# A change to a kernel

A Trainium2 kernel in raw Bass. Each change is traced through the code before it is run; then its result is given, and at the end why.

## The inputs

From the reference program:

~~~python
kernel_name = 'mk_prb_d1_jaxref_r8_94a32c'
~~~

The reference program's inputs, by name, type and shape:

~~~text
L0_attn_x: float32 [4, 1024, 128]
L0_attn_Wq: float32 [128, 128]
L0_attn_Wk: float32 [128, 64]
L0_attn_Wv: float32 [128, 64]
L0_attn_memory: float32 [64, 64]
L0_attn_memory_norm: float32 [64]
L0_attn_memory_weight: float32 [1]
L0_ffn_gw1: float32 [32, 128]
L0_ffn_gb1: float32 [32]
L0_ffn_gw2: float32 [8, 32]
L0_ffn_gb2: float32 [8]
L0_ffn_qWm: float32 [128, 128]
L0_ffn_qU: float32 [8, 128, 16]
L0_ffn_qS: float32 [8, 16]
L0_ffn_qV: float32 [8, 16, 128]
L0_ffn_qb: float32 [128]
L0_ffn_kWm: float32 [128, 128]
L0_ffn_kU: float32 [8, 128, 16]
L0_ffn_kS: float32 [8, 16]
L0_ffn_kV: float32 [8, 16, 128]
L0_ffn_kb: float32 [128]
L0_ffn_vWm: float32 [128, 128]
L0_ffn_vU: float32 [8, 128, 16]
L0_ffn_vS: float32 [8, 16]
L0_ffn_vV: float32 [8, 16, 128]
L0_ffn_vb: float32 [128]
L0_ffn_oWm: float32 [128, 128]
L0_ffn_oU: float32 [8, 128, 16]
L0_ffn_oS: float32 [8, 16]
L0_ffn_oV: float32 [8, 16, 128]
L0_ffn_ob: float32 [128]
~~~

## The kernel

This version passes the check below. Parts that the changes do not touch are left out, as marked.

~~~python
import concourse.bass as bass
from concourse import mybir
from contextlib import ExitStack
FP32 = mybir.dt.float32
BF16 = mybir.dt.bfloat16
ALU = mybir.AluOpType
ACT = mybir.ActivationFunctionType
AX = mybir.AxisListType
def attention_mix_kernel(nc, x, w_attn, w_main, u_t, v_er, s_er, b_qkv, b_o, g_w1, g_b1, g_w2, g_b2,
                         mem_aug, mem_w, ident_in, before_in, out):
    B, S, D = x.shape
    E = g_w2.shape[1]
    GH = g_w1.shape[1]
    HD = 8
    NH = D // HD
    T = S // 128
    J = 4
    HG = NH // J
    RG = 2 * HG
    RU = 2 * RG
    NG = B * RG
    NU = 2 * NG
    HQ = S // 2
    ST = HQ // 128
    GC = J * HD
    MW = D // 2 + 1
    SCALE = float(HD) ** -0.5
    EPS = 1e-5
    PARTS = 3
# ... lines 30 to 35 stand in the diff
    SHIFTS = 8
    JOB = 16 * PARTS
    q_parts = nc.dram_tensor("q_parts", (NG, J, PARTS, HD, S), BF16, kind="Internal").ap()
    k_parts = nc.dram_tensor("k_parts", (NG, J, PARTS, HD, S), BF16, kind="Internal").ap()
    ctx = ExitStack()
    with ctx:
        def sb(name, shape, dt=FP32):
            return ctx.enter_context(nc.sbuf_tensor(name, shape, dt))
        def sem(name):
            return ctx.enter_context(nc.semaphore(name))
# ... lines 46 to 59 left out
        ident = sb("ident", [128, 128])
        before = sb("before", [1, E, E])
# ... lines 62 to 90 left out
        mem_inv = sb("mem_inv", [128, 2, ST, 2])
        v_all = sb("v_all", [128, 2 * RG, T, J, HD])
        v_now = sb("v_now", [128, 2, T, J, 32])
        exp_q = sb("exp_q", [128, 2, 2, S], BF16)
        exp_k = sb("exp_k", [128, 2, 2, S], BF16)
# ... lines 96 to 103 stand in the diff
        ctx_all = sb("ctx_all", [128, 2 * RU, ST, GC])
        ctx_b = elu_t[:, :].rearrange("p (t d) -> p t d", t=T)
        ctx_t = sb("ctx_t", [128, S])
        mixed = sb("mixed", [128, T, D])
        psum = ctx.enter_context(nc.psum_tensor("psum", [128, 8 * 512], FP32))
        def bank(n, k=1):
            return psum[:, n * 512:(n + k) * 512]
        def slot(n):
            return bank(3 + 2 * (n % 2), 2)
        pv_bank = bank(7)
# ... lines 114 to 156 left out
        shift_loaded = sem("shift_loaded")
        v_staged = sem("v_staged")
        scores_ready = sem("scores_ready")
        exp_done = sem("exp_done")
        pv_done = sem("pv_done")
        pv_evac = sem("pv_evac")
        ring_full = sem("ring_full")
        ring_free = sem("ring_free")
        maxima_turned = sem("maxima_turned")
# ... lines 166 to 172 stand in the diff
        ct_evac = sem("ct_evac")
        moe_ready = sem("moe_ready")
        mix_ready = sem("mix_ready")
        x_mixed = sem("x_mixed")
        out_summed = sem("out_summed")
        out_stored = sem("out_stored")
        last_stored = sem("last_stored")
        ACT_TAKES = 14
        GATE_STEPS = 12
        TAKE = {"x": 1, "q": 3, "k": 5, "v": 7}
        def take(name, part):
# ... lines 184 to 192 stand in the diff
            return 0 <= s < LAST
        def has_pv(s):
            return 0 <= s - 1 < LAST
        def turns_heads(u):
# ... lines 197 to 211 stand in the diff
        D_ROW = {3: ("out", 0), 4: ("hidden", 0), 5: ("logits", 0), 7: ("gates", 0), 8: ("weights", 0),
                 10: ("memory", 0), 11: ("memory", 1)}
        OF_OUTPUT = ("turn", "out", "share", "gather", "mix", "store")
# ... lines 215 to 217 left out
        def placed(table, u):
            if 0 <= u < NU and u % RU in table:
                name, part = table[u % RU]
                r = row_of(name, u // RU)
# ... lines 222 to 227 stand in the diff
                  (5, 7): [[("gate", 2)], [("gate", 3)]], (6, 0): [[("gate", 4)], [("gate", 5)]],
                  (6, 1): [[("gate", 6)], [("gate", 7)]], (6, 2): [[("gate", 8)], [("gate", 9)]],
                  (6, 4): [[("gate", 10)], [("gate", 11)]], (6, 5): [[("gate", 12)], [("gate", 13)]],
                  (7, 1): [[("elu", 0)], []], (7, 4): [[("elu", 1)], []],
                  (7, 7): [[("ug", 0), ("ug", 1)], [("ug", 2), ("ug", 3)]]}
        SCALAR = {(6, 0): [("gate exp", 0)], (6, 1): [("neg", 0)], (6, 2): [("neg", 1)], (6, 3): [("tanh", 0)],
                  (6, 4): [("tanh", 1)], (6, 6): [("exp", 0)], (6, 7): [("exp", 1)]}
        POOL = {(0, 5): [("gather", 0)], (1, 7): [("mix", 0)], (4, 0): [("store", 0)], (5, 7): [("split", 0)],
                (7, 7): [("split", 1)], (12, 0): [("memory", 0)], (12, 3): [("split", 2)], (13, 7): [("split", 3)]}
        T_FIRST = {-13: [("hidden", 0, bank(7))], -12: [("logits", 0, bank(7))], -10: [("memory", 0, bank(0, 2))],
                   -8: [("memory", 1, bank(0, 2))], -5: [("gates", 0, bank(2))], -3: [("weights", 0, bank(7))],
                   -2: [("q", 2, bank(0)), ("q", 3, bank(1))],
                   -1: [("k", 2, bank(2)), ("k", 3, bank(7)), ("v", 2, bank(0)), ("v", 3, bank(1))]}
        V_FIRST = {-13: [[("hidden", 0)], []], -12: [[("logits", 0)], [("gate", 2)]],
                   -11: [[("gate", 3)], [("gate", 4)]], -10: [[("memory", 0), ("gate", 5)], [("gate", 6)]],
                   -9: [[("gate", 7)], [("gate", 8)]], -8: [[("memory", 1), ("gate", 9)], [("gate", 10)]],
                   -7: [[("gate", 11)], [("gate", 12)]], -6: [[("gate", 13)], []], -5: [[("gates", 0)], []],
                   -4: [[("ug", 0), ("ug", 1), ("ug", 2), ("ug", 3)], []], -3: [[("weights", 0)], []]}
        def load_rows(eng, dst, at0, parts, runs, done):
            for block, count, part in runs:
                at = at0 + HD * block
                eng.dma_start(dst[at:at + HD * count, :, :],
                              parts[HD * part:HD * (part + count)]).then_inc(done, 16)
        def load_exp(eng, dst, slot_no, parts, group, runs):
            for h in range(2):
                rows = parts[group].rearrange("(p h) c d s -> h (c d) p s", h=2)[h]
                load_rows(eng, dst[:, slot_no, :, :], 64 * h, rows, runs, exp_loaded)
# ... lines 255 to 261 left out
        def store_parts(eng, k, b, done):
            for c, part in enumerate((part_hi[:, k, :], part_mid[:, k % 2, :], part_lo[:, k % 2, :])):
                dst, at = ((q_parts, c), (k_parts, PARTS - 1 - c))[k % 2]
                first = b * RG + (k // 2) * HG
                eng.dma_start(dst[first:first + HG, :, at, :, :].rearrange("g j d s -> (g j) d s"),
# ... lines 267 to 273 left out
        def _(sp):
# ... lines 275 to 284 left out
            load_exp(sp, exp_q, 0, q_parts, 0, Q_RUNS)
            load_exp(sp, exp_k, 0, k_parts, 0, K_RUNS)
            load_max(sp, 1)
# ... lines 288 to 300 stand in the diff
                    sp.wait_ge(scores_ready, J * 2 * T * g + 1)
                    load_exp(sp, exp_q, (g + 1) % 2, q_parts, g + 1, Q_RUNS)
                    load_exp(sp, exp_k, (g + 1) % 2, k_parts, g + 1, K_RUNS)
# ... lines 304 to 312 left out
            for h in range(2):
                sp.wait_ge(out_summed, B + h)
                sp.dma_start(out[B - 1, h * HQ:(h + 1) * HQ].rearrange("(t p) d -> p t d", p=128),
                             mixed[:, h * ST:(h + 1) * ST, :]).then_inc(last_stored, 16)
            sp.wait_ge(last_stored, 32)
            sp.wait_ge(out_stored, 16 * (B - 1))
        @block.gpsimd
        def _(pool):
# ... lines 321 to 329 left out
            for h in range(2):
                pool.memset(exp_k[64 * h + 32:64 * h + 64, :, :, :].bitcast(FP32), TWO_ONES).then_inc(exp_init, 1)
# ... lines 332 to 334 left out
            pool.memset(v_now[:, :, :, :, HD:HD + 1], 1.0).then_inc(init_done, 1)
            pool.wait_ge(init_done, 2)
            def stage_v(g):
# ... lines 338 to 341 left out
                pool.tensor_copy(v_now[:, g % 2, :, :, 0:HD], v_all[:, g % (2 * RG), :, :, :]).then_inc(v_staged, 1)
            def split(k, b):
# ... lines 344 to 354 left out
                pool.tensor_tensor(rest[:, :], full[:, k, :], part_hi[:, k, :], ALU.subtract)
                pool.tensor_tensor(part_mid[:, k % 2, :], full[:, k, :], part_hi[:, k, :],
                                   ALU.subtract).then_inc(split_step, 1)
                pool.wait_ge(split_step, n + 2)
                pool.tensor_tensor(part_lo[:, k % 2, :], rest[:, :], part_mid[:, k % 2, :],
                                   ALU.subtract).then_inc(split_step, 1)
                pool.wait_ge(split_step, n + 3)
                store_parts(pool, k, b, q_or_k)
            def add_memory(b):
# ... lines 364 to 366 left out
                pool.tensor_tensor(am, am, ob_row[:, :].unsqueeze(1).to_broadcast([128, T, D]),
# ... lines 368 to 371 left out
            def gather(o, groups):
                for hg in groups:
                    pool.wait_ge(heads_taken, o * RU + RU // 2 + 2 * hg + 2)
                    pool.wait_ge(elu_ready, min(o + 2, B))
                    done = pool.tensor_copy(
                        ctx_b[:, :, hg * GC:(hg + 1) * GC].rearrange("p (h t) c -> p h t c", h=2),
                        ctx_all[:, (o % 2) * RU + RU // 2 + 2 * hg:(o % 2) * RU + RU // 2 + 2 * hg + 2, :, :])
                    if hg == groups[-1]:
                        done.then_inc(ctx_gathered, 1)
            def mix(o):
                pool.wait_ge(mix_ready, o + 1)
                pool.wait_ge(x_step, o * 2 + 2)
                pool.tensor_tensor(mixed[:, :, :], mixed[:, :, :], x_all[:, o * T:(o + 1) * T, :],
                                   ALU.add).then_inc(x_mixed, 1)
# ... lines 386 to 399 stand in the diff
                    r = row_of(name, b)
                    if r is None:
                        continue
                    if name == "gather":
                        gather(r, range(HG))
                    elif name == "mix":
                        mix(r)
                    elif name == "store":
                        store_out(r)
                    elif name == "split":
                        split(part, r)
                    elif name == "memory":
# ... lines 412 to 417 stand in the diff
            act.dma_start(w_a[:, :, :], w_attn).then_inc(w_first, 16)
            for dst, src in WEIGHTS:
                act.dma_start(dst, src).then_inc(w_loaded, 16)
            act.wait_ge(w_loaded, 16 * len(WEIGHTS))
            nc.scalar.activation(mw[:, 1:2], mw[:, 0:1], ACT.Exp, scale=-1.0).then_inc(gate_exp, 1)
            def empty(name, part, b, src):
                n = take(name, part)
                half = slice((part % 2) * HQ, (part % 2 + 1) * HQ)
                branch = part // 2
                if n == 3 and b > 0:
                    act.wait_ge(q_stored, b * (2 * JOB) - JOB)
                    act.wait_ge(k_stored, b * (2 * JOB) - JOB)
                    act.wait_ge(elu_ready, b)
                act.wait_ge(to_act, b * ACT_TAKES + n)
                if name == "x":
                    nc.scalar.activation(xnt[:, half], src, ACT.Identity,
                                         accum_out=pooled[:, part:part + 1]).then_inc(act_took, 1)
                elif name == "v":
                    tiles = slice((part % 2) * ST, (part % 2 + 1) * ST)
                    first = (b % 2) * RG + branch * HG
                    heads = v_all[:, first:first + HG, tiles, :, :].rearrange("p g t j d -> p t g (j d)")
                    nc.scalar.activation(heads, src.rearrange("p (t g c) -> p t g c", t=ST, g=HG),
                                         ACT.Identity).then_inc(act_took, 1)
                else:
                    k = 2 * branch + (name == "k")
                    off = bias[:, k % 2:k % 2 + 1] if branch else 0.0
                    nc.scalar.activation(full[:, k, half], src, ACT.Identity, bias=off).then_inc(act_took, 1)
            def round_hi(name, part):
                k = int(name == "k")
                half = slice(part * HQ, (part + 1) * HQ)
                act.wait_ge(act_took, take(name, part))
                done = nc.scalar.activation(part_hi[:, k, half], full[:, k, half], ACT.Identity)
                if part:
                    done.then_inc(hi_ready, 1)
            def prepare(name, part, b):
                half = slice(part * HQ, (part + 1) * HQ)
                if name == "gate exp":
                    act.wait_ge(gate_step, b * GATE_STEPS + 2)
                    nc.scalar.activation(gate_e[:, :], logits[:, :], ACT.Exp,
                                         bias=gate_s[:, 0:1]).then_inc(gate_exp, 1)
                elif name == "neg":
                    act.wait_ge(act_took, b * ACT_TAKES + take("q", 1))
                    nc.scalar.activation(elu_a[:, half], full[:, 0, half], ACT.Relu, scale=-1.0).then_inc(neg_ready, 1)
                elif name == "tanh":
                    act.wait_ge(neg_ready, b * 2 + (part + 1))
                    nc.scalar.activation(elu_t[:, half], elu_a[:, half], ACT.Tanh, scale=-0.5)
                elif name == "exp":
                    if b > 0:
                        act.wait_ge(x_step, b * 2)
                    nc.scalar.activation(elu_e[:, half], elu_a[:, half], ACT.Exp, scale=-1.0).then_inc(tanh_ready, 1)
            def empty_turned(h, o, src):
# ... lines 469 to 474 stand in the diff
            for n, name in enumerate(("x", "q", "k")):
                for h in range(2):
                    empty(name, h, 0, bank(2 + 2 * n + h))
                    if n:
                        round_hi(name, h)
            for name in ("neg", "tanh", "exp"):
                for h in range(2):
                    prepare(name, h, 0)
            for h in range(2):
                empty("v", h, 0, bank(h))
            for s in range(FIRST, 0):
                if s == -11:
                    prepare("gate exp", 0, 0)
# ... lines 488 to 513 stand in the diff
            first = (o % 2) * RU + RU // 2 + 2 * hg
            nc.scalar.activation(ctx_b[:, :, hg * GC:(hg + 1) * GC].rearrange("p (h t) c -> p h t c", h=2),
                                 ctx_all[:, first:first + 2, :, :], ACT.Identity).then_inc(ctx_gathered, 1)
            for h in range(2):
                empty_turned(h, o, bank(h))
        @block.tensor
        def _(pe):
            def taken(name, part, b):
                if name in TAKE:
                    pe.wait_ge(act_took, b * ACT_TAKES + take(name, part))
                elif name == "turn":
                    pe.wait_ge(ct_evac, b * 2 + part + 1)
                elif name == "hidden":
                    pe.wait_ge(hidden_ready, b + 1)
                elif name == "logits":
                    pe.wait_ge(gate_step, b * GATE_STEPS + 1)
                elif name == "gates":
                    pe.wait_ge(scale_taken, b + 1)
                elif name == "memory":
                    pe.wait_ge(memory_taken, b * 2 + part + 1)
                elif name == "weights":
                    pe.wait_ge(weights_ready, b + 1)
                elif name == "out":
                    pe.wait_ge(out_summed, b + 1)
            def prepare(name, part, b, dst):
                h, branch = part % 2, part // 2
                if name == "x":
                    pe.wait_ge(xn_ready, b * 2 + (h + 1))
                    for t in range(ST):
                        last = nc.tensor.transpose(dst[:, t * 128:(t + 1) * 128], xn[:, h * ST + t, :], ident[:, :])
                    last.then_inc(to_act, 1)
                elif name in ("q", "k"):
# ... lines 546 to 549 left out
                    nc.tensor.matmul(dst, w, xnt[:, h * HQ:(h + 1) * HQ], start=True, stop=True).then_inc(to_act, 1)
                elif name == "v":
                    w = (w_now if branch else w_a)[:, 2, :]
                    for t in range(ST):
                        rows = slice((h * ST + t) * 128, (h * ST + t + 1) * 128)
                        last = nc.tensor.matmul(dst[:, t * D:(t + 1) * D], xnt[:, rows], w, start=True, stop=True)
                    last.then_inc(to_act, 1)
                elif name == "hidden":
# ... lines 558 to 561 left out
                    for half in range(2):
                        last = nc.tensor.matmul(dst[0:GH, 0:1], gw1[:, :], pooled[:, half:half + 1],
                                                start=(half == 0), stop=(half == 1))
                    last.then_inc(hidden_full, 1)
# ... lines 566 to 569 left out
                elif name == "gates":
                    pe.wait_ge(gates_ready, b + 1)
                    nc.tensor.matmul(dst[:, 192:193], gate_rep[:, :, :].rearrange("b e r -> b (e r)"),
                                     ident[0:1, 0:1], start=True, stop=True).then_inc(gates_full, 1)
                elif name == "memory":
# ... lines 575 to 577 left out
                    for t in range(ST):
                        rows = slice((part * ST + t) * 128, (part * ST + t + 1) * 128)
                        last = nc.tensor.matmul(dst[:, 256 * t:256 * t + 2 * MW], elu_a[:, rows], mem_sb[:, :],
                                                start=True, stop=True)
                    last.then_inc(memory_full, 1)
                elif name == "weights":
                    pe.wait_ge(ug_ready, b + 1)
                    for w in range(4):
                        last = nc.tensor.matmul(dst[:, w * D:(w + 1) * D], v_sb[:, w, :], ug[:, w, :],
                                                start=True, stop=True)
                    last.then_inc(weights_full, 1)
                elif name == "turn":
                    pe.wait_ge(ctx_gathered, b + 1 + (b == B - 1))
                    for t in range(ST):
                        last = nc.tensor.transpose(dst[:, t * 128:(t + 1) * 128], ctx_b[:, h * ST + t, :],
                                                   ident[:, :])
                    last.then_inc(ct_ready, 1)
            def out_half(h, o, dst):
                pe.wait_ge(ct_evac, o * 2 + (h + 1))
                for t in range(ST):
                    rows = slice((h * ST + t) * 128, (h * ST + t + 1) * 128)
# ... lines 599 to 625 stand in the diff
                                          max_k[64 * c:64 * c + KR, mg % 2, 2 * p + h, :], start=True, stop=True)
                mm.then_inc(ring_full, 1)
# ... lines 628 to 646 stand in the diff
                u, t = q // T, q % T
                pe.wait_ge(exp_done, J * (q + 1))
                if t == 0:
                    if u >= 1:
                        pe.wait_ge(pv_evac, u)
                    if u % 2 == 0:
                        pe.wait_ge(v_staged, u // 2 + 1)
                for j in range(J):
# ... lines 655 to 672 stand in the diff
                for h in range(2):
                    prepare(name, h, 0, bank((2 + 2 * n + h) % 8))
            pe.wait_ge(act_took, 8)
            for s in range(FIRST, END):
                u, kt = s // T, s % T
                if s < 0:
                    for name, part, dst in T_FIRST.get(s, ()):
# ... lines 680 to 685 stand in the diff
                        elif (name, part) == ("k", 3):
                            taken("weights", 0, 0)
                        elif name == "v":
                            taken("q", part, 0)
                        prepare(name, part, 0, dst)
                if s == 0:
# ... lines 692 to 703 stand in the diff
                    scores(s, 2)
                if has_pv(s):
# ... lines 706 to 722 stand in the diff
                out_half(h, B - 1, bank(5 + h)).then_inc(moe_ready, 1)
        @block.vector
        def _(dve):
            def variance(part, k):
                for t in range(part.start, part.stop):
                    last = nc.vector.bn_stats(bn_st[:, t, :], x_all[:, t, :])
                last.then_inc(ln_step, 1)
                dve.wait_ge(ln_step, 5 * k + 1)
                for t in range(part.start, part.stop):
                    last = nc.vector.bn_aggr(bn_mv[:, t, :], bn_st[:, t, :])
                last.then_inc(ln_step, 1)
                dve.wait_ge(ln_step, 5 * k + 2)
                nc.vector.tensor_scalar(rstd[:, 1, part], bn_mv[:, part, 1], EPS, None, ALU.add).then_inc(pow_in, 1)
            def inverse_root(part, k):
                first, var, tmp = (rstd[:, i, part] for i in range(3))
                dve.wait_ge(pow_out, k + 1)
                nc.vector.tensor_tensor(tmp, first, first, ALU.mult).then_inc(ln_step, 1)
                dve.wait_ge(ln_step, 5 * k + 3)
                nc.vector.tensor_tensor(tmp, tmp, var, ALU.mult).then_inc(ln_step, 1)
                dve.wait_ge(ln_step, 5 * k + 4)
                nc.vector.tensor_scalar(tmp, tmp, -0.5, 1.5, ALU.mult, ALU.add).then_inc(ln_step, 1)
                dve.wait_ge(ln_step, 5 * k + 5)
                nc.vector.tensor_tensor(first, first, tmp, ALU.mult).then_inc(ln_done, 1)
                dve.wait_ge(ln_done, k + 1)
            def normalise(j, b):
                for t in (2 * j, 2 * j + 1):
                    at = b * T + t
                    last = nc.vector.tensor_scalar(xn[:, t, :], x_all[:, at, :], bn_mv[:, at, 0:1],
                                                   rstd[:, 0, at:at + 1], ALU.subtract, ALU.mult)
                if j % 2:
                    last.then_inc(xn_ready, 1)
# ... lines 754 to 759 left out
            for k in range(2):
# ... lines 761 to 763 left out
                nc.vector.tensor_tensor(first_rest, full[:, k, :], part_hi[:, k, :],
                                        ALU.subtract).then_inc(first_step, 1)
# ... lines 766 to 768 left out
                nc.vector.tensor_tensor(part_lo[:, k, :], first_rest, part_mid[:, k, :],
                                        ALU.subtract).then_inc(first_split, 1)
# ... lines 771 to 773 left out
            nc.vector.tensor_scalar(gw1[:, :], gw1[:, :], 1.0 / S, None, ALU.mult).then_inc(w_scaled, 1)
# ... lines 775 to 777 left out
            nc.vector.reciprocal(mw[:, 2:3], mw[:, 1:2]).then_inc(w_scaled, 1)
            dve.wait_ge(w_scaled, 3)
            nc.vector.tensor_scalar(mw[:, 3:4], mw[:, 2:3], -1.0, 1.0, ALU.mult, ALU.add).then_inc(w_scaled, 1)
            dve.wait_ge(w_scaled, 4)
            weighted = mem_sb[:, :].rearrange("p (a c) -> p a c", a=2)[:, :, 0:MW - 1]
            nc.vector.tensor_scalar(weighted, weighted, mw[:, 2:3], None, ALU.mult).then_inc(w_scaled, 1)
# ... lines 784 to 819 left out
            def prepare(name, part, b, src=None):
# ... lines 821 to 832 left out
                elif name == "gates":
                    dve.wait_ge(gates_full, b + 1)
                    nc.vector.tensor_scalar(gs[:, :], s_sb[:, :], src[:, 192:193], None,
                                            ALU.mult).then_inc(scale_taken, 1)
                elif name == "ug":
                    if part == 0:
                        dve.wait_ge(scale_taken, b + 1)
                    last = nc.vector.tensor_scalar(ug[:, part, :], u_sb[:, part, :], gs[:, part:part + 1], None,
                                                   ALU.mult)
                    if part == 3:
                        last.then_inc(ug_ready, 1)
                elif name == "elu" and part == 0:
                    dve.wait_ge(tanh_ready, b * 2 + 2)
                    nc.vector.scalar_tensor_tensor(elu_t[:, :], elu_e[:, :], 1.0, elu_t[:, :], ALU.add,
                                                   ALU.mult).then_inc(elu_step, 1)
# ... lines 848 to 851 left out
                elif name == "memory":
                    num = src.rearrange("p (t n) -> p t n", t=ST)[:, :, 0:2 * MW].rearrange(
                        "p t (a c) -> p t a c", a=2)
                    dve.wait_ge(memory_full, b * 2 + (part + 1))
                    nc.vector.reciprocal(mem_inv[:, part, :, :], num[:, :, :, MW - 1]).then_inc(memory_inv, 1)
                    dve.wait_ge(memory_inv, b * 2 + (part + 1))
                    nc.vector.tensor_tensor(a_mem[:, part * ST:(part + 1) * ST, :, :], num[:, :, :, 0:MW - 1],
                                            mem_inv[:, part, :, :].unsqueeze(3).to_broadcast([128, ST, 2, MW - 1]),
                                            ALU.mult).then_inc(memory_taken, 1)
                elif name == "weights":
                    dve.wait_ge(weights_full, b + 1)
                    nc.vector.tensor_tensor(wo_all[:, b, :], src[:, 3 * D:4 * D], w_m[:, 3, :], ALU.add)
# ... lines 864 to 871 stand in the diff
                        ctx_all[:, first:first + 2, :, :], mw[:, 3:4], None, ALU.mult)
                    if part == HG - 1:
                        last.then_inc(mix_ready, 1)
                elif name == "out":
                    dve.wait_ge(x_mixed, b + 1)
                    dve.wait_ge(moe_ready, b + 1)
                    nc.vector.tensor_tensor(mixed[:, :, :], src.rearrange("p (t d) -> p t d", t=T), mixed[:, :, :],
                                            ALU.add).then_inc(out_summed, 1)
            def work(table, key, point, b):
                for name, part in table.get(key, ((), ()))[point]:
                    r = row_of(name, b)
                    if r is not None:
                        prepare(name, part, r)
            def first_work(s, point):
                for name, part in V_FIRST.get(s, ((), ()))[point]:
                    src = [dst for n, q, dst in T_FIRST.get(s, ()) if (n, q) == (name, part)]
                    prepare(name, part, 0, *src)
            def maximum(s, h):
# ... lines 890 to 920 stand in the diff
            for s in range(FIRST, END):
                u, kt = s // T, s % T
                b, v = u // RU, u % RU
                for h in range(2):
                    if s < 0:
                        first_work(s, h)
                    elif s < LAST:
# ... lines 928 to 940 stand in the diff
                rows = mixed[:, h * ST:(h + 1) * ST, :]
                nc.vector.tensor_tensor(rows, bank(5 + h).rearrange("p (t d) -> p t d", t=ST), rows,
                                        ALU.add).then_inc(out_summed, 1)
def kernel(**inputs):
# ... lines 945 to 949 left out
    E, D, R = a["ffn_qU"].shape
# ... lines 951 to 978 left out
    for name, v in arrays.items():
        v = np.ascontiguousarray(v)
        maps[f"in_{name}"] = v
        args.append(nc.dram_tensor(f"in_{name}", v.shape, mybir.dt.from_np(v.dtype), kind="ExternalInput").ap())
# ... lines 983 to 986 left out
~~~

## The check

Each version is built for the chip and then run in the instruction-level simulator with its race detector on. The run must end, and the outputs must be finite and agree with the reference within bounds. A version can fail by a data race, a semaphore race, a deadlock, NaN or inf, wrong values, a read of memory that it has not written, or a refusal by the build. The simulator fills memory that was never written with NaN and refuses most reads of bytes that still belong to an earlier tile.

## Change 1, to the kernel above

~~~diff
--- before.py
+++ after.py
@@ -30,6 +30,7 @@
     TWO_ONES = 1.0 + 0x3F80 / 2 ** 23
     KR = 6 * HD
     KX = KR + 2
+    HEADS = ST * J * (HD + 1)
     Q_RUNS = [(0, 3, 0), (3, 2, 0), (5, 1, 0)]
     K_RUNS = [(0, 3, 0), (3, 2, 1), (5, 1, 2)]
     LOADS = 2 * (len(Q_RUNS) + len(K_RUNS))
@@ -96,8 +97,10 @@
         max_q = sb("max_q", [128, 2, J, S], BF16)
         max_k = sb("max_k", [128, 2, J, HQ], BF16)
         neg_max = sb("neg_max", [128, 2, 16])
-        shift_hi = sb("shift_hi", [16, 2, 128], BF16)
-        shift_lo = sb("shift_lo", [16, 2, 128], BF16)
+        top = sb("top", [128, 2, 16], BF16)
+        max_parts = sb("max_parts", [128, 2, 2, 16])
+        shift = sb("shift", [32, 2, 128], BF16)
+        heads_sb = sb("heads_sb", [128, 2, ST, J, HD + 1])
         p_exp = sb("p_exp", [128, 2, J, HQ])
         pv_sb = sb("pv_sb", [128, 2, HQ])
         sum_inv = sb("sum_inv", [128, 2, ST, J])
@@ -166,7 +169,9 @@
         maxima_taken = sem("maxima_taken")
         heads_turned = sem("heads_turned")
         heads_taken = sem("heads_taken")
-        hi_done = sem("hi_done")
+        heads_copied = sem("heads_copied")
+        top_done = sem("top_done")
+        maxima_split = sem("maxima_split")
         inv_done = sem("inv_done")
         ctx_gathered = sem("ctx_gathered")
         ct_ready = sem("ct_ready")
@@ -184,9 +189,9 @@
             return TAKE[name] + part % 2 + 6 * (part // 2)
         LEAD = T + T // 2 + 1
         FIRST, LAST = -LEAD, NU * T
-        END = LAST + T // 2
+        END = LAST + 1
         N_MAX = 2 * LAST
-        K_TURN, K_ACT, K_DVE = 3, 5, 6
+        K_TURN, K_ACT, K_DVE = 4, 7, 2
         def has_max(s):
             return 0 <= s + LEAD < LAST
         def has_scores(s):
@@ -197,15 +202,6 @@
             return 0 <= u - 1 < NU
         def turns_maxima(u):
             return 0 <= u + 1 < NU
-        def max_slot(kt, h):
-            return 2 * kt + h + (kt > K_TURN) + (kt > K_DVE)
-        def score_turn(kt, j):
-            return J * kt + j + (kt > K_ACT or (kt == K_ACT and j >= 2))
-        def score_bank(kt, j):
-            return bank(score_turn(kt, j) % 3)
-        TURN_SLOT = slot(2 * K_TURN + 2)
-        DVE_SLOT = slot(2 * K_DVE + 3)
-        ACT_BANK = bank((J * K_ACT + 2) % 3)
         A_ROW = {0: ("x", 0), 1: ("turn", 0), 2: ("turn", 1), 3: ("x", 1), 4: ("q", 0), 5: ("q", 1), 6: ("k", 0),
                  7: ("k", 1), 8: ("v", 0), 9: ("v", 1), 10: ("q", 2), 11: ("q", 3), 12: ("k", 2), 13: ("k", 3),
                  14: ("v", 2), 15: ("v", 3)}
@@ -222,6 +218,25 @@
                 if r is not None:
                     return name, part, r
             return None
+        score_ring, slot_ring = [], []
+        for s in range(FIRST, LAST):
+            u, kt = s // T, s % T
+            if has_max(s):
+                slot_ring += [("max", 2 * (s + LEAD)), ("max", 2 * (s + LEAD) + 1)]
+            if kt == K_DVE and placed(D_ROW, u):
+                slot_ring.append(("task", u))
+            for j in range(J if has_scores(s) else 0):
+                score_ring.append(("score", J * s + j))
+                if j == 1 and kt == K_TURN:
+                    score_ring.append(("turn", u))
+                if j == 1 and kt == K_ACT and placed(A_ROW, u):
+                    score_ring.append(("task", u))
+        score_place = {entry: i for i, entry in enumerate(score_ring)}
+        slot_place = {entry: i for i, entry in enumerate(slot_ring)}
+        def score_bank(name, n):
+            return bank(score_place[name, n] % 3)
+        def max_slot(name, n):
+            return slot(slot_place[name, n])
         VECTOR = {(0, 0): [[("norm", 0)], []], (0, 2): [[("norm", 1)], []], (2, 0): [[("norm", 2)], []],
                   (2, 2): [[("norm", 3)], []], (1, 0): [[("share", 0)], []], (1, 1): [[("share", 1)], []],
                   (1, 2): [[("share", 2)], []], (1, 4): [[("share", 3)], []],
@@ -288,13 +303,13 @@
             def place_shift(unit):
                 sp.wait_ge(maxima_taken, unit + 1)
                 half, g = unit % 2, unit // 2
-                for c, src in enumerate((shift_hi, shift_lo)):
+                for c in range(2):
                     for h in range(2):
                         row = 64 * h + KR + c
                         for p in range(2):
-                            first = (2 * h + p) * ST
+                            first = 16 * c + (2 * h + p) * ST
                             sp.dma_start(exp_q[row:row + 1, g % 2, p, half * HQ:(half + 1) * HQ],
-                                         src[first:first + ST, half, :]).then_inc(shift_loaded, 16)
+                                         shift[first:first + ST, half, :]).then_inc(shift_loaded, 16)
             place_shift(0)
             for g in range(NG):
                 if g + 1 < NG:
@@ -386,14 +401,35 @@
             def store_out(o):
                 pool.wait_ge(out_summed, o + 1)
                 pool.dma_start(out[o].rearrange("(t p) d -> p t d", p=128), mixed[:, :, :]).then_inc(out_stored, 16)
+            def split_maxima(unit):
+                pool.wait_ge(ring_free, 16 * (unit + 1))
+                pool.tensor_copy(top[:, unit % 2, :], neg_max[:, unit % 2, :]).then_inc(top_done, 1)
+                pool.wait_ge(top_done, unit + 1)
+                if unit >= 2:
+                    pool.wait_ge(maxima_turned, unit - 1)
+                pool.tensor_copy(max_parts[:, unit % 2, 0, :], top[:, unit % 2, :])
+                pool.tensor_tensor(max_parts[:, unit % 2, 1, :], neg_max[:, unit % 2, :], top[:, unit % 2, :],
+                                   ALU.subtract).then_inc(maxima_split, 1)
+            def divide_heads(unit):
+                heads = heads_sb[:, unit % 2, :, :, :]
+                pool.wait_ge(inv_done, unit + 1)
+                pool.tensor_tensor(ctx_all[:, unit % (2 * RU), :, :].rearrange("p t (j d) -> p t j d", j=J),
+                                   heads[:, :, :, 0:HD],
+                                   sum_inv[:, unit % 2, :, :].unsqueeze(3).to_broadcast([128, ST, J, HD]),
+                                   ALU.mult).then_inc(heads_taken, 1)
             stage_v(0)
             first_root(slice(T, B * T), 1)
+            split_maxima(0)
             add_memory(0)
             split(2, 0)
             split(3, 0)
             for s in range(LAST):
                 u, kt = s // T, s % T
                 b, v = u // RU, u % RU
+                if kt == 3 and turns_maxima(u):
+                    split_maxima(u + 1)
+                if kt == 6 and turns_heads(u):
+                    divide_heads(u - 1)
                 if kt == 2 and u % 2 == 0 and u // 2 + 1 < NG:
                     stage_v(u // 2 + 1)
                 for name, part in POOL.get((v, kt), ()):
@@ -412,6 +448,7 @@
                         add_memory(r)
             gather(B - 1, range(HG - 1))
             mix(B - 1)
+            divide_heads(NU - 1)
         @block.scalar
         def _(act):
             act.dma_start(ident[:, :], ident_in).then_inc(w_first, 16)
@@ -469,6 +506,19 @@
                 act.wait_ge(ct_ready, o * 2 + (h + 1))
                 nc.scalar.activation(ctx_t[:, h * HQ:(h + 1) * HQ], src, ACT.Identity,
                                      bias=bias[:, 2:3]).then_inc(ct_evac, 1)
+            def take_turned(u, src):
+                if turns_heads(u):
+                    if u >= 3:
+                        act.wait_ge(heads_taken, u - 2)
+                    act.wait_ge(heads_turned, u)
+                    nc.scalar.activation(heads_sb[:, (u - 1) % 2, :, :, :].rearrange("p t j c -> p (t j c)"),
+                                         src[:, 0:HEADS], ACT.Identity).then_inc(heads_copied, 1)
+                if turns_maxima(u):
+                    act.wait_ge(maxima_turned, u + 2)
+                    if u >= 1:
+                        act.wait_ge(shift_loaded, 16 * SHIFTS * u)
+                    nc.scalar.activation(shift[:, (u + 1) % 2, :], src[0:32, 256:384],
+                                         ACT.Identity).then_inc(maxima_taken, 1)
             def evacuate(unit):
                 act.wait_ge(pv_done, T * (unit + 1))
                 nc.scalar.activation(pv_sb[:, unit % 2, :], pv_bank, ACT.Identity).then_inc(pv_evac, 1)
@@ -488,26 +538,31 @@
                 for name, part, src in T_FIRST.get(s, ()):
                     if name in TAKE:
                         empty(name, part, 0, src)
+                if s == K_TURN - T:
+                    take_turned(-1, bank(0))
             for s in range(LAST):
                 u, kt = s // T, s % T
                 for j in range(J):
                     if j == 0 and s >= 2:
                         act.wait_ge(pv_done, s - 1)
                     act.wait_ge(scores_ready, J * s + j + 1)
-                    nc.scalar.activation(p_exp[:, s % 2, j, :], score_bank(kt, j), ACT.Exp,
+                    nc.scalar.activation(p_exp[:, s % 2, j, :], score_bank("score", J * s + j), ACT.Exp,
                                          scale=SCALE).then_inc(exp_done, 1)
+                    if j == 1 and kt == K_TURN:
+                        take_turned(u, score_bank("turn", u))
                     if j == 1 and kt == K_ACT and placed(A_ROW, u):
                         name, part, r = placed(A_ROW, u)
                         if name == "turn":
-                            empty_turned(part, r, ACT_BANK)
+                            empty_turned(part, r, score_bank("task", u))
                         else:
-                            empty(name, part, r, ACT_BANK)
+                            empty(name, part, r, score_bank("task", u))
                 if kt == 0 and u >= 1:
                     evacuate(u - 1)
                 for name, part in SCALAR.get((u % RU, kt), ()):
                     if u // RU + 1 < B:
                         prepare(name, part, u // RU + 1)
             evacuate(NU - 1)
+            take_turned(NU, bank(2))
             o, hg = B - 1, HG - 1
             act.wait_ge(heads_taken, NU)
             act.wait_ge(ctx_gathered, B)
@@ -599,27 +654,35 @@
                     last = nc.tensor.matmul(dst[:, t * 128:(t + 1) * 128], ctx_t[:, rows], wo_all[:, o, :],
                                             start=True, stop=True)
                 return last
+            def score_bank_free(name, n):
+                i = score_place[name, n]
+                if i >= 3:
+                    name, n = score_ring[i - 3]
+                    if name == "score":
+                        pe.wait_ge(exp_done, n + 1)
+                    elif name == "task":
+                        taken(*placed(A_ROW, n))
+                    elif turns_maxima(n):
+                        pe.wait_ge(maxima_taken, n + 2)
+                    else:
+                        pe.wait_ge(heads_copied, n)
+            def slot_free(name, n):
+                i = slot_place[name, n]
+                if i >= 2:
+                    name, n = slot_ring[i - 2]
+                    if name == "max":
+                        pe.wait_ge(ring_free, n + 1)
+                    else:
+                        taken(*placed(D_ROW, n))
             def maxima(s, h):
-                u, kt = s // T, s % T
                 n = 2 * (s + LEAD) + h
                 mu, mt = (s + LEAD) // T, (s + LEAD) % T
                 mg, half, p, t = mu // 2, mu % 2, mt // ST, mt % ST
-                if h == 0 and kt in (K_TURN + 1, K_DVE + 1):
-                    if n >= 1:
-                        pe.wait_ge(ring_free, n)
-                elif h == 1 and kt == K_TURN + 1:
-                    if turns_heads(u):
-                        pe.wait_ge(heads_taken, u)
-                    if turns_maxima(u):
-                        pe.wait_ge(maxima_taken, u + 2)
-                elif h == 1 and kt == K_DVE + 1 and placed(D_ROW, u):
-                    taken(*placed(D_ROW, u))
-                elif n >= 2:
-                    pe.wait_ge(ring_free, n - 1)
+                slot_free("max", n)
                 if half == 0 and mt == 0 and h == 0:
                     pe.wait_ge(max_loaded[mg % 2], 16 * LOADS * (mg // 2 + 1))
                 q0 = half * HQ + t * 128
-                dst = slot(max_slot(kt, h))
+                dst = max_slot("max", n)
                 for c in range(2):
                     mm = nc.tensor.matmul(dst[:, c * HQ:(c + 1) * HQ],
                                           max_q[64 * c:64 * c + KR, mg % 2, 2 * p + h, q0:q0 + 128],
@@ -628,19 +691,14 @@
             def scores(s, j):
                 u, kt = s // T, s % T
                 n = J * s + j
-                if kt == K_ACT + 1 and j == 0 and placed(A_ROW, u):
-                    taken(*placed(A_ROW, u))
-                elif kt == K_ACT and j >= 2:
-                    pe.wait_ge(exp_done, n - 1)
-                elif n >= 3:
-                    pe.wait_ge(exp_done, n - 2)
+                score_bank_free("score", n)
                 g, half = u // 2, u % 2
                 if kt == 0 and j == 0:
                     if half == 0:
                         pe.wait_ge(exp_loaded, 16 * LOADS * (g + 1))
                     pe.wait_ge(shift_loaded, 16 * SHIFTS * (u + 1))
                 at, p = 64 * (j % 2), j // 2
-                nc.tensor.matmul(score_bank(kt, j), exp_k[at:at + KX, g % 2, p, kt * 128:(kt + 1) * 128],
+                nc.tensor.matmul(score_bank("score", n), exp_k[at:at + KX, g % 2, p, kt * 128:(kt + 1) * 128],
                                  exp_q[at:at + KX, g % 2, p, half * HQ:(half + 1) * HQ],
                                  start=True, stop=True).then_inc(scores_ready, 1)
             def pv(q):
@@ -655,18 +713,19 @@
                     last = nc.tensor.matmul(pv_bank[32 * j:32 * j + 32, :], v_now[:, (u // 2) % 2, t, j, :],
                                             p_exp[:, q % 2, j, :], start=(t == 0), stop=(t == T - 1))
                 last.then_inc(pv_done, 1)
-            def turn(u):
-                pe.wait_ge(ring_free, min(2 * (T * u + K_TURN + LEAD) + 1, N_MAX))
+            def turn(u, dst):
                 if turns_heads(u):
-                    if u >= 2:
-                        pe.wait_ge(heads_taken, u - 1)
                     pe.wait_ge(pv_evac, u)
                     for t in range(ST):
-                        last = nc.tensor.transpose(TURN_SLOT[:, t * 128:(t + 1) * 128],
-                                                   pv_sb[:, (u - 1) % 2, t * 128:(t + 1) * 128], ident[:, :])
+                        last = nc.tensor.matmul(dst[:, t * J * (HD + 1):(t + 1) * J * (HD + 1)],
+                                                pv_sb[:, (u - 1) % 2, t * 128:(t + 1) * 128],
+                                                ident[:, :].rearrange("p (j c) -> p j c", j=J)[:, :, 0:HD + 1],
+                                                start=True, stop=True)
                     last.then_inc(heads_turned, 1)
                 if turns_maxima(u):
-                    nc.tensor.transpose(TURN_SLOT[0:16, 512:512 + 128], neg_max[:, (u + 1) % 2, :],
+                    pe.wait_ge(maxima_split, u + 2)
+                    nc.tensor.transpose(dst[0:32, 256:384],
+                                        max_parts[:, (u + 1) % 2, :, :].rearrange("p c n -> p (c n)"),
                                         ident[:, :]).then_inc(maxima_turned, 1)
             pe.wait_ge(w_first, 32)
             for n, name in enumerate(("x", "q", "k", "v")):
@@ -680,6 +739,8 @@
                         if (name, part) == ("memory", 1):
                             taken("memory", 0, 0)
                         elif (name, part) == ("q", 2):
+                            pe.wait_ge(maxima_taken, 1)
+                        elif (name, part) == ("q", 3):
                             taken("memory", 1, 0)
                         elif (name, part) == ("k", 2):
                             taken("gates", 0, 0)
@@ -692,12 +753,18 @@
                     pe.wait_ge(act_took, ACT_TAKES)
                 if has_max(s):
                     maxima(s, 0)
+                if s == K_TURN - T:
+                    taken("memory", 1, 0)
+                    turn(-1, bank(0))
                 if has_scores(s):
                     scores(s, 0)
                     scores(s, 1)
+                    if kt == K_TURN:
+                        score_bank_free("turn", u)
+                        turn(u, score_bank("turn", u))
                     if kt == K_ACT and placed(A_ROW, u):
-                        pe.wait_ge(exp_done, J * s)
-                        prepare(*placed(A_ROW, u), ACT_BANK)
+                        score_bank_free("task", u)
+                        prepare(*placed(A_ROW, u), score_bank("task", u))
                 if has_max(s):
                     maxima(s, 1)
                 if has_scores(s):
@@ -706,17 +773,17 @@
                     pv(s - 1)
                 if has_scores(s):
                     scores(s, 3)
-                if kt == K_TURN and (turns_heads(u) or turns_maxima(u)):
-                    turn(u)
                 if kt == K_DVE and placed(D_ROW, u):
-                    pe.wait_ge(ring_free, min(2 * (s + LEAD) + 1, N_MAX))
+                    slot_free("task", u)
                     name, part, r = placed(D_ROW, u)
+                    dst = max_slot("task", u)
                     if name == "out":
-                        out_half(0, r, DVE_SLOT[:, 0:512])
-                        out_half(1, r, DVE_SLOT[:, 512:1024]).then_inc(moe_ready, 1)
+                        out_half(0, r, dst[:, 0:512])
+                        out_half(1, r, dst[:, 512:1024]).then_inc(moe_ready, 1)
                     else:
-                        prepare(name, part, r, DVE_SLOT)
+                        prepare(name, part, r, dst)
             pe.wait_ge(exp_done, LAST * J)
+            turn(NU, bank(2))
             for h in range(2):
                 prepare("turn", h, B - 1, bank(h))
             for h in range(2):
@@ -864,8 +931,10 @@
                     nc.vector.tensor_tensor(w_now[:, :, :], src[:, 0:3 * D].rearrange("p (w o) -> p w o", w=3),
                                             w_m[:, 0:3, :], ALU.add).then_inc(weights_ready, 1)
                 elif name == "share":
-                    if part == 0 and b > 0:
-                        dve.wait_ge(out_stored, b * 16)
+                    if part == 0:
+                        dve.wait_ge(heads_taken, b * RU + RU // 2)
+                        if b > 0:
+                            dve.wait_ge(out_stored, b * 16)
                     first = (b % 2) * RU + 2 * part
                     last = nc.vector.tensor_scalar(
                         mixed[:, :, part * GC:(part + 1) * GC].rearrange("p (h t) c -> p h t c", h=2),
@@ -890,31 +959,16 @@
                 n = 2 * (s + LEAD) + h
                 mu, mt = (s + LEAD) // T, (s + LEAD) % T
                 col = 8 * h + mt
+                if mt == 0 and h == 0 and mu >= 2:
+                    dve.wait_ge(maxima_split, mu - 1)
                 dve.wait_ge(ring_full, n + 1)
-                nc.vector.tensor_reduce(neg_max[:, mu % 2, col:col + 1], slot(max_slot(s % T, h)), AX.X, ALU.max,
+                nc.vector.tensor_reduce(neg_max[:, mu % 2, col:col + 1], max_slot("max", n), AX.X, ALU.max,
                                         negate=True).then_inc(ring_free, 1)
-            def take_turned(u):
-                heads = TURN_SLOT[:, 0:512].rearrange("p (t j c) -> p t j c", t=ST, j=J)
-                turned = TURN_SLOT[0:16, 512:512 + 128]
-                if turns_heads(u):
-                    dve.wait_ge(heads_turned, u)
-                    nc.vector.reciprocal(sum_inv[:, (u - 1) % 2, :, :], heads[:, :, :, HD]).then_inc(inv_done, 1)
-                if turns_maxima(u):
-                    dve.wait_ge(maxima_turned, u + 2)
-                    if u >= 1:
-                        dve.wait_ge(shift_loaded, 16 * SHIFTS * u)
-                    nc.vector.tensor_copy(shift_hi[:, (u + 1) % 2, :], turned).then_inc(hi_done, 1)
-                if turns_heads(u):
-                    dve.wait_ge(inv_done, u)
-                    nc.vector.tensor_tensor(
-                        ctx_all[:, (u - 1) % (2 * RU), :, :].rearrange("p t (j d) -> p t j d", j=J),
-                        heads[:, :, :, 0:HD],
-                        sum_inv[:, (u - 1) % 2, :, :].unsqueeze(3).to_broadcast([128, ST, J, HD]),
-                        ALU.mult).then_inc(heads_taken, 1)
-                if turns_maxima(u):
-                    dve.wait_ge(hi_done, u + 2)
-                    nc.vector.tensor_tensor(shift_lo[:, (u + 1) % 2, :], turned, shift_hi[:, (u + 1) % 2, :],
-                                            ALU.subtract).then_inc(maxima_taken, 1)
+            def invert_sums(unit):
+                dve.wait_ge(heads_copied, unit + 1)
+                if unit >= 2:
+                    dve.wait_ge(heads_taken, unit - 1)
+                nc.vector.reciprocal(sum_inv[:, unit % 2, :, :], heads_sb[:, unit % 2, :, :, HD]).then_inc(inv_done, 1)
             prepare("elu", 0, 0)
             prepare("elu", 1, 0)
             inverse_root(slice(T, B * T), 1)
@@ -928,13 +982,14 @@
                         work(VECTOR, (v, kt), h, b)
                     if has_max(s):
                         maximum(s, h)
-                if kt == K_TURN and (turns_heads(u) or turns_maxima(u)):
-                    take_turned(u)
                 if kt == K_DVE and placed(D_ROW, u):
-                    prepare(*placed(D_ROW, u), DVE_SLOT)
+                    prepare(*placed(D_ROW, u), max_slot("task", u))
+                if kt == 5 and turns_heads(u):
+                    invert_sums(u - 1)
                 if s == LAST - T // 2:
                     for part in range(HG):
                         prepare("share", part, B - 1)
+            invert_sums(NU - 1)
             dve.wait_ge(x_mixed, B)
             for h in range(2):
                 dve.wait_ge(moe_ready, B - 1 + h + 1)
~~~

### Trace

1. The diff, in order.
   - `HEADS = ST * J * (HD + 1)` is a new constant.
   - `shift_hi`/`shift_lo` give way to `top`, `max_parts`, `shift` and `heads_sb`.
   - `hi_done` gives way to `heads_copied`, `top_done` and `maxima_split`.
   - `END`, `K_TURN`, `K_ACT`, `K_DVE` become `LAST + 1`, 4, 7, 2.
   - The slot and bank arithmetic is replaced by the lists `score_ring` (banks 0-2) and `slot_ring` (banks 3-4 and 5-6).
   - `place_shift` reads rows `16 * c + ...` of `shift`.
   - Pool gains `split_maxima` (kt 3) and `divide_heads` (kt 6, and once at the end).
   - ACT gains `take_turned`, at s = -4, at kt 4 and at the end.
   - PE gains `score_bank_free` and `slot_free`; `turn` takes a bank and moves between scores 1 and 2.
   - DVE loses `take_turned`, gains `invert_sums` (kt 5), a wait in `maximum` and a wait in `share`.

2. Sizes. A score half fills a bank, so HQ = 512, S = 1024, T = 8, ST = 4. With D = 128: HG = 4, RG = 8, RU = 16, LEAD = 13, HEADS = 144. The SBUF growth is 64 + 256 + 512 + 1152 - 1024 = 960 bytes per partition, which is small; the full total cannot be formed.

3. Does the slot ring match PE's order? PE issues max h=0, max h=1, then the kt 2 task, as the list does. The max two entries after a task waits through `taken(*placed(D_ROW, n))`; a task waits on the first max of its step. For s < 0, `placed` rejects negative u. The order agrees.

4. Does the score ring match? PE issues scores 0 and 1, turn or task, then scores 2 and 3; the list appends after j == 1. An entry following a turn by three waits `maxima_taken >= n + 2`. ACT raises that after its heads copy, and the ScalarE queue is strict FIFO, so both reads of the bank are finished. For the last unit the wait falls to `heads_copied >= n`, which `take_turned(n)` brings to n. This closes.

5. Bank 0 before the loop. PE at s = -4 waits `taken("memory", 1, 0)`, then transposes into rows 0-31, columns 256-383. `q` part 2 at s = -2 waits `maxima_taken` 1 before reusing bank 0, and `q` part 3 waits memory part 1 for bank 1. The first scores wait `act_took` 14. No overlap is left.

6. Who writes the new operands before they are read? `split_maxima(0)` waits `ring_free` 16, met by DVE at s = -6. It writes `top`, waits `top_done`, writes both halves of `max_parts` and increments `maxima_split` to 1. `turn(-1)` waits exactly 1. Transposing [128, 32] gives 32 rows: hi in 0-15, lo in 16-31, as `place_shift` expects. ACT rounds to bf16: hi is exact already, lo rounds as before.

7. Reuse of those buffers. For unit k, `max_parts` is rewritten after `maxima_turned >= k - 1`, which is unit k - 2 transposed. `neg_max` is rewritten after `maxima_split >= mu - 1`, unit mu - 2 split. `shift` in `take_turned(u)` waits 128u, all DMAs through unit u - 1, the former user of its slot. These counts are right.

8. Is unit u + 1's maximum complete by kt 3 of u? Its steps are s = 8u - 5 to 8u + 2, so kt 2 is the last. No cycle there.

9. The heads. `turn(u)` waits `pv_evac >= u`; each of four matmuls writes 36 columns, 0-143 in all, picking 9 of each 32 identity columns. `start=True` clears bits, not data, so the separate writes in one bank keep each other's values. These sit clear of columns 256-383. PSUM is read by ACT only; Pool reads `heads_sb` and `sum_inv` in SBUF, which is legal since GpSimd must not touch PSUM. The moving operand is [128, 4, 9] against a flat 36-column output; counts agree.

10. Reuse of `heads_sb`: `take_turned(u)` waits `heads_taken >= u - 2`, meaning unit u - 3 divided, the former user of slot (u - 1) % 2. `invert_sums(unit)` waits `heads_taken >= unit - 1`, unit - 2 divided. Right.

11. Who now raises `heads_taken`, and who waits for it? The only increment is in Pool's `divide_heads(unit)`, bringing it to unit + 1. In the loop it is issued by `if kt == 6 and turns_heads(u): divide_heads(u - 1)`. Waiters are ACT, DVE and Pool's own `gather`: `pool.wait_ge(heads_taken, o * RU + RU // 2 + 2 * hg + 2)`.

12. When does `gather` run? The table, untouched, has `(0, 5): [("gather", 0)]`. `row_of` is left out, but `gather` is in `OF_OUTPUT`, and at v = 0 only the previous batch's units can be ready, so o = b - 1. For o = 0 this is u = 16, kt = 5, s = 133.

13. Counts on Pool at that point. The divisions issued before it: u = 1 kt 6 divides unit 0, through u = 15 kt 6, which divides unit 14. The semaphore is at most 15. `gather(0, range(HG))` asks for hg = 0: 10, hg = 1: 12, hg = 2: 14, hg = 3: 0 + 8 + 6 + 2 = 16. The sixteenth increment is `divide_heads(15)`, issued at u = 16, kt = 6, which stands later in Pool's own stream. In general the need is (o + 1) * RU and the supply (o + 1) * RU - 1.

14. Can anything else supply it? The old DVE `take_turned`, which incremented at kt 3 of u = 16, ahead of kt 5, is removed. ACT raises only `heads_copied`, DVE only `inv_done`. Pool stops for ever at hg = 3.

15. Does this need B >= 2? Yes. `inverse_root(slice(T, B * T), 1)` and `first_root(slice(T, B * T), 1)` would cover nothing for B = 1, and `out[B - 1]` is stored apart from earlier ones. So B >= 2 and the branch is reached.

16. Consequence: PE at u = 17, kt 4 waits `maxima_split >= 19` from Pool's `split_maxima(18)`, never issued, and the rest of the engines follow. Elsewhere the tail is sound: `gather(B - 1, range(HG - 1))` needs only up to hg = 2, count B * RU - 2, below the B * RU - 1 then issued; and the last ACT gather waits `heads_taken` NU, after `divide_heads(NU - 1)`.

17. DVE `share` waits `b * RU + RU // 2`, with b = 0: 8, reached long before u = 17. Closed.

18. Weighing. No race or build fault was found in the printed lines; the flattened matmul shape in step 9 is the small remaining doubt. The Pool self-wait is met on every schedule at the first batch boundary, before any output is complete. The forecast is a deadlock, with Pool stuck in `gather(0)` waiting for `heads_taken` 16 that its own later `divide_heads(15)` would give.

Verdict before the run: it deadlocks (chance of passing: 3 in 100).

### Result

The version failed with a data race.

~~~text
PsumBankConflict: PSUM bank conflict (core 0): Activation READ(psum) and the earlier PE WRITE(psum) both use PSUM bank 1, partitions 0-31, and nothing orders them: the earlier instruction is PE instruction #255 and engine Activation is only synchronized with PE instructions through #254.
Prior Instruction I-8125 :  PE Matmult wait:S[maxima_split]>=3 out=[dt.float32@psum_set+768:[[4096, 32], [1, 128]]] in=[dt.float32@ident_set:[[128, 128], [1, 128]], dt.float32@max_parts_set:[[64, 128], [1, 32]]] start_tensor_calc=True stop_tensor_calc=True is_transpose=True tile_size=(128, 32) tile_position=(0, 0)  update:S[maxima_turned]++1
Current Instruction I-2564 : ACT Activation wait:S[heads_turned]>=1 out=[dt.float32@heads_sb_set:[[288, 128], [1, 144]]] in=[dt.float32@psum_set+512:[[4096, 128], [1, 144]], 0, 1, 0] func=ActivationFunctionType.Identity  update:S[heads_copied]++1
~~~

## Trying a fix

ACT's read of columns 0-143 of bank 1, waiting `heads_turned` >= 1, meets PE #255, the maxima transpose at psum+768, which waits `maxima_split` >= 3. Both belong to `take_turned(1)`/`turn(1)`: PE signals `heads_turned` before that transpose, and the new ACT function waits `maxima_turned` only after its heads copy. Disjoint columns still share bank and quadrant. ACT must wait `maxima_turned` before its first read; splitting the bank would disturb the ring. Behind this, steps 11 to 14 found a real shortage: `gather` of output 0 needs `heads_taken` 16 while Pool has issued 15 divisions. Its row is likely b - 1, as `row_of` is left out. Moving the table entry to (0, 6) puts it after `divide_heads(15)`, issued earlier in that same step.

~~~diff
--- before.py
+++ after.py
@@ -248,5 +248,5 @@
         SCALAR = {(6, 0): [("gate exp", 0)], (6, 1): [("neg", 0)], (6, 2): [("neg", 1)], (6, 3): [("tanh", 0)],
                   (6, 4): [("tanh", 1)], (6, 6): [("exp", 0)], (6, 7): [("exp", 1)]}
-        POOL = {(0, 5): [("gather", 0)], (1, 7): [("mix", 0)], (4, 0): [("store", 0)], (5, 7): [("split", 0)],
+        POOL = {(0, 6): [("gather", 0)], (1, 7): [("mix", 0)], (4, 0): [("store", 0)], (5, 7): [("split", 0)],
                 (7, 7): [("split", 1)], (12, 0): [("memory", 0)], (12, 3): [("split", 2)], (13, 7): [("split", 3)]}
         T_FIRST = {-13: [("hidden", 0, bank(7))], -12: [("logits", 0, bank(7))], -10: [("memory", 0, bank(0, 2))],
@@ -508,4 +508,6 @@
                                      bias=bias[:, 2:3]).then_inc(ct_evac, 1)
             def take_turned(u, src):
+                if turns_maxima(u):
+                    act.wait_ge(maxima_turned, u + 2)
                 if turns_heads(u):
                     if u >= 3:
@@ -515,5 +517,4 @@
                                          src[:, 0:HEADS], ACT.Identity).then_inc(heads_copied, 1)
                 if turns_maxima(u):
-                    act.wait_ge(maxima_turned, u + 2)
                     if u >= 1:
                         act.wait_ge(shift_loaded, 16 * SHIFTS * u)
~~~

ACT now reads the turn bank only after both PE writers finish. PE already waits for `maxima_split` before later scores, and Pool's supply for it needs no heads copy of the same unit, so no cycle appears. The gather finds its sixteenth division issued, and PE's turn task comes at u = 17, kt 7, well after. The remaining risk lies in left-out waits tuned to the old task positions, and in a hidden fault at the batch boundary or tail. Chance of passing: 77 in 100.

The patched version passed the check.

The run confirms the cure in the simulator; the patched version was not run on a chip. It adds no order beyond the need: PE's heads matmuls and maxima transpose both end before ACT's first read. The "must" of the try is too strong: by the printed lines, PE could instead have waited for `heads_copied` to reach u before the transpose. Given up is the overlap of the heads copy with the wait for the transpose; `gather` starts one step later. Neither hunk ran alone, so the stall and its cure rest on recounting and on the left-out `row_of`, as the try says.

## Why change 1 failed

The rule is in the Trainium skill's PSUM page: guard by bank and quadrant, not by address. That page measured overlapping TensorE writes and ScalarE reads at disjoint columns as a hardware error, with reads often wrong. A chip would be harmed whenever the two overlap. Before the change, heads and maxima lay in different banks of `TURN_SLOT`.

For the gather: a wait is met by nothing that stands later in the waiting engine's own stream. DVE's division at kt 3 used to supply it.

The trace in hindsight. The gap opens in step 9. "These sit clear of columns 256-383" is true of the columns, but it was taken as separation enough, and no question followed about when ACT reads relative to the transpose. Step 4 checked reuse of the bank after both reads, not the reads against the second write. Step 18 is false where it concludes that the printed lines hold no race: both waits that leave the read and the write unordered are printed.

The ranking was also wrong. The race stands at u = 1, while the stall of steps 11-14 would come at u = 16.

That second fault recounts correctly, provided that the left-out `row_of` places output 0 at u = 16. The deadlock itself never showed in a run, because the race ended the first one. The patched version puts the division ahead of the gather on Pool and ran to the end, which agrees with the count but does not prove that hunk was needed.

To carry over. When two PE results share a PSUM bank, check that each access by another engine is ordered against every PE write to that bank and quadrant, not merely to the columns it touches: either it waits for the write, or the write waits for it.
